# A change to a kernel

A Trainium2 kernel in Tile. Each change is traced through the code before it is run; then its result is given, and at the end why.

## The inputs

The reference program's inputs, by name, type and shape:

~~~text
L0_attn_x: float32 [4, 1024, 128]
L0_attn_Wz0: float32 [128, 128]
L0_attn_bz0: float32 [128]
L0_attn_Wh0: float32 [128, 128]
L0_attn_bh0: float32 [128]
L0_attn_Wz1: float32 [128, 128]
L0_attn_bz1: float32 [128]
L0_attn_Wh1: float32 [128, 128]
L0_attn_bh1: float32 [128]
L0_ffn_slot_init: float32 [64, 128]
L0_ffn_w1: float32 [256, 64]
L0_ffn_b1: float32 [64]
L0_ffn_w2: float32 [64, 64]
L0_ffn_b2: float32 [64]
L0_ffn_tau: float32 [1]
L0_ffn_Wih: float32 [384, 128]
L0_ffn_Whh: float32 [384, 128]
L0_ffn_bih: float32 [384]
L0_ffn_bhh: float32 [384]
L0_ffn_wq: float32 [128, 32]
L0_ffn_bq: float32 [32]
L0_ffn_wk: float32 [128, 32]
L0_ffn_bk: float32 [32]
L0_ffn_wv: float32 [128, 128]
L0_ffn_bv: float32 [128]
L0_ffn_ln_g: float32 [128]
L0_ffn_ln_b: float32 [128]
L0_ffn_wvp: float32 [128, 128]
L0_ffn_bvp: float32 [128]
L0_ffn_wo: float32 [128, 128]
L0_ffn_bo: float32 [128]
L1_attn_Wq: float32 [128, 128]
L1_attn_bq: float32 [128]
L1_attn_Wk: float32 [128, 128]
L1_attn_bk: float32 [128]
L1_attn_Wv: float32 [128, 128]
L1_attn_bv: float32 [128]
L1_attn_Wo: float32 [128, 128]
L1_attn_bo: float32 [128]
L1_attn_sample_idx: int32 [35]
L1_ffn_gate_w: float32 [2, 128]
L1_ffn_w1: float32 [2, 128, 512]
L1_ffn_b1: float32 [2, 512]
L1_ffn_w2: float32 [2, 512, 128]
L1_ffn_b2: float32 [2, 128]
L1_ffn_sw1: float32 [128, 512]
L1_ffn_sb1: float32 [512]
L1_ffn_sw2: float32 [512, 128]
L1_ffn_sb2: float32 [128]
L2_attn_Wq: float32 [128, 1024]
L2_attn_bq: float32 [1024]
L2_attn_Wk: float32 [128, 1024]
L2_attn_bk: float32 [1024]
L2_attn_Wv: float32 [128, 1024]
L2_attn_bv: float32 [1024]
L2_attn_Wo: float32 [1024, 128]
L2_attn_bo: float32 [128]
L2_ffn_router_w: float32 [8, 128]
L2_ffn_w13: float32 [8, 128, 512]
L2_ffn_w2: float32 [8, 256, 128]
L3_attn_norm_w: float32 [128]
L3_attn_skip_w: float32 [256, 128]
L3_attn_in_w: float32 [256, 128]
L3_attn_conv_w: float32 [256, 1, 4]
L3_attn_conv_b: float32 [256]
L3_attn_wd1: float32 [64, 256]
L3_attn_wd2: float32 [256, 64]
L3_attn_wd2_b: float32 [256]
L3_attn_wb: float32 [16, 256]
L3_attn_wc: float32 [16, 256]
L3_attn_A_log: float32 [256, 16]
L3_attn_W_D: float32 [256]
L3_attn_out_w: float32 [128, 256]
L3_ffn_Wr: float32 [128, 8]
L3_ffn_br: float32 [8]
L3_ffn_W1: float32 [8, 128, 512]
L3_ffn_b1: float32 [8, 512]
L3_ffn_W2: float32 [8, 512, 128]
L3_ffn_b2: float32 [8, 128]
~~~

## The kernel

This version passes the check below. Parts that the changes do not touch are left out, as marked.

~~~python
import math
from contextlib import ExitStack, nullcontext
from itertools import chain, islice
import numpy as np
import concourse.bass as bass
import concourse.tile as tile
from concourse import mybir
F32 = mybir.dt.float32
I32 = mybir.dt.int32
U32 = mybir.dt.uint32
AF = mybir.ActivationFunctionType
ALU = mybir.AluOpType
AX = mybir.AxisListType
B, T, D = 4, 1024, 128
P = 128
NC = T // P
EPS = 1e-5
NS, TOPK, DQ, DH = 64, 8, 32, 64
NH1, HD1, NU, NSAMP = 16, 8, 35, 35
HU = NH1 * NU
JR, NJ = 112, 5
HS = NSAMP + 1
HID1 = 512
NH2, HD2 = 16, 64
VW = HD2 + 1
# ... lines 26 to 30 left out
ND = DDELTA + 1 + 2 * NST
F3 = 512
TOP_P = 0.8
NEG = -3.0e38
SYNC = mybir.DependencyInfo(mybir.DependencyClass.Sync, mybir.DependencyReason.DATA)
def weave(*gens):
    gens = list(gens)
    while gens:
        for g in gens[:]:
            if next(g, gens) is gens:
                gens.remove(g)
class Net:
    def __init__(self, ctx, tc, io):
        self.tc, self.nc, self.io = tc, tc.nc, io
        nc = self.nc
        self.const = ctx.enter_context(tc.tile_pool(name="const", bufs=1))
        self.sm = ctx.enter_context(tc.tile_pool(name="small", bufs=2))
        c = self.const
        self.xN = [c.tile([P, NC, D], F32, name=f"xN{b}") for b in range(B)]
        self.xT = [c.tile([P, T], F32, name=f"xT{b}") for b in range(B)]
# ... lines 51 to 60 left out
        self.ones = c.tile([P, P], F32, name="ones")
        nc.vector.memset(self.ones, 1.0)
    def banks(self, **tags):
        ctx = ExitStack()
        self.psq = {
            t: ctx.enter_context(
                self.tc.tile_pool(name=f"ps_{t}", bufs=n, space=bass.MemoryType.PSUM)
            )
            for t, n in tags.items()
        }
        return ctx
    def bank(self, tag):
        return lambda shape, name: self.psb(tag, shape, name)
    def load(self, name, shape, pool=None, tag=None, eng=None):
        pool = pool or self.const
        t = pool.tile(shape, F32, name=f"sb_{name}", tag=tag or f"sb_{name}")
        src = self.io[name]
        (eng or self.nc.sync).dma_start(out=t, in_=src)
        return t
    def col(self, name, n=P, i=0):
        o = COLS[name][0] + i
        return self.cols[0:n, o : o + 1]
    def psb(self, tag, shape, name):
        free = int(np.prod(shape[1:]))
        p, o = self.psq[tag], 0
        if isinstance(p, tuple):
            p, o = p
        else:
            p = p.tile([P, 512], F32, name=name, tag=tag)
        v = p[0 : shape[0], o : o + free]
        if len(shape) == 3:
            v = v.rearrange("p (a b) -> p a b", b=shape[2])
        return v
    def mm(self, out, lhsT, rhs, start=True, stop=True):
        return self.nc.tensor.matmul(out=out, lhsT=lhsT, rhs=rhs, start=start, stop=stop)
    def tr(self, out, in_):
        n = in_.shape[0]
        self.nc.tensor.transpose(out, in_, self.ident[0:n, 0:n])
    def to_features(self, src, b, c0, g, ps=None):
        for c1 in range(0, g, 4):
            n = min(4, g - c1)
            pt = ps([P, n, P], "pt")
            for c in range(n):
                self.tr(pt[:, c, :], src[:, c1 + c, :])
            o = (c0 + c1) * P
            self.nc.scalar.copy(
                self.xT[b][:, o : o + n * P], pt.rearrange("p a b -> p (a b)")
            )
    def rsqrt(self, x, out, y, t):
        v = self.nc.vector
        i32 = mybir.dt.int32
        v.tensor_scalar(
            y.bitcast(i32), x.bitcast(i32), -0.5, float(0x5F375A86), ALU.mult, ALU.add
        )
        for k in range(3):
            v.tensor_mul(t, y, y)
            v.scalar_tensor_tensor(t, t, -0.5, x, ALU.mult, ALU.mult)
            v.scalar_tensor_tensor(out if k == 2 else y, t, 1.5, y, ALU.add, ALU.mult)
    def norm(self, *a, **k):
        for f in self.norm_parts(*a, **k):
            pass
    def norm_parts(self, pool, r, b, c0, g, last=False, ps=None, act=False, slow=False, rows=True):
        nc = self.nc
        st = self.sm.tile([P, g, 6], F32, name="ln_st")
        mv = ps([P, g, 2], "pmv") if act and "ff" in self.psq else self.sm.tile([P, g, 2], F32, name="ln_mv")
        for c in range(g):
            nc.vector.bn_stats(st[:, c, :], r[:, c, :])
        for c in range(g):
            nc.vector.bn_aggr(mv[:, c, :], st[:, c, :])
        if slow:
            yield
        rs = self.sm.tile([P, g], F32, name="ln_rs")
        sd = self.sm.tile([P, g], F32, name="ln_sd")
        sy = self.sm.tile([P, g], F32, name="ln_sy")
        st = self.sm.tile([P, g], F32, name="ln_t")
        nc.vector.tensor_single_scalar(sd, mv[:, :, 1], EPS, ALU.add)
        self.rsqrt(sd, rs, sy, st)
        if act:
            nm = self.sm.tile([P, g], F32, name="ln_nm")
            nc.vector.scalar_tensor_tensor(nm, mv[:, :, 0], -1.0, rs, ALU.mult, ALU.mult)
        if slow:
            yield
        for c in range(g):
            x = self.xN[b][:, c0 + c, :]
            if act:
                nc.scalar.activation(
                    x, r[:, c, :], AF.Identity, bias=nm[:, c : c + 1], scale=rs[:, c : c + 1]
                )
            else:
                nc.vector.tensor_scalar(
                    x, r[:, c, :], mv[:, c, 0:1], rs[:, c : c + 1], ALU.subtract, ALU.mult
                )
        x = self.xN[b][:, c0 : c0 + g, :]
        if last:
            nc.sync.dma_start(
                out=self.io["out"][b, c0 * P : (c0 + g) * P, :].rearrange(
                    "(c p) d -> p c d", p=P
                ),
                in_=x,
            )
        elif rows:
            yield
            if slow:
                yield
            self.to_features(x, b, c0, g, ps)
    def l0_load(self, pool):
        def ld(name, *shape):
            return self.load(name, list(shape), pool)
        return dict(
            w1=ld("w_slot1", P, 2, DH),
            w2=ld("w_slot2", DH + 1, NS),
            wg=ld("w_gru", P, 2, 3 * D),
            wa=ld("w_slota", P, 2 * DQ + 3 * D),
            rows=ld("slot_rows", NS, 3, D),
        )
    def l0_gru(self, b, ps, w, nb, wp):
# ... lines 177 to 180 left out
        for ly in range(2):
            hv = wp.tile([P, T], F32, name="gru_h", bufs=8)
            for h in range(2):
# ... lines 184 to 186 left out
                g = wp.tile([P, 512], F32, name="gru_g")
                nc.scalar.activation(g, ph, AF.Sigmoid, bias=self.col(f"bh{ly}"))
                nc.vector.scalar_tensor_tensor(
                    g, ph, nb[:, 2 + ly : 3 + ly], g, ALU.add, ALU.max
# ... lines 191 to 193 left out
                z = wp.tile([P, 512], F32, name="gru_z")
                nc.scalar.activation(z, pz, AF.Sigmoid, bias=self.col(f"bz{ly}"))
                a = wp.tile([P, 512], F32, name="gru_a")
                nc.scalar.activation(a, pz, AF.Sigmoid, bias=nb[:, ly : ly + 1], scale=-1.0)
                yield
                nc.gpsimd.tensor_mul(z, z, g)
                yield
                nc.vector.tensor_tensor_scan(
                    hv[:, s], a, z, hv[:, 511:512] if h else 0.5, ALU.mult, ALU.add
                )
                yield
            src = hv
        r = wp.tile([P, T], F32, name="gru_h", bufs=8).rearrange("p (c d) -> p c d", d=D)
        for h in range(2):
            c1 = 4 * h
            pt = ps([P, 4, P], "pt")
# ... lines 210 to 212 left out
            yield
            yield from self.norm_parts(wp, r[:, c1 : c1 + 4, :], b, c1, 4, ps=ps, act=True)
            yield
    def l0_slots(self, W, sp):
        nc = self.nc
        slots = sp.tile([P, NS], F32, name="slots")
        nc.sync.dma_start(out=slots, in_=self.io["slotT"])
        s2 = sp.tile([P, 2, NS], F32, name="slots2")
        nc.vector.tensor_copy(s2, slots[:, None, :].to_broadcast([P, 2, NS]))
        smean = sp.tile([P, 1], F32, name="smean")
        nc.vector.reduce_sum(smean, slots, AX.X)
        nc.vector.tensor_scalar_mul(smean, smean, 1.0 / NS)
        pb = self.psb("g0", [DH, 1], "pb")
        self.mm(pb, W["w1"][:, 1, :], smean)
        hb = sp.tile([DH, 1], F32, name="hb")
        nc.vector.tensor_add(hb, pb, self.col("s_b1", DH))
        rt = sp.tile([P, 1], F32, name="rt")
        nc.vector.tensor_scalar_mul(rt, self.col("tau"), -1.0)
        nc.vector.tensor_max(rt, rt, self.col("tau"))
        nc.vector.tensor_scalar_add(rt, rt, 0.1)
        nc.vector.reciprocal(rt, rt)
        brz = sp.tile([P, 3], F32, name="brz")
        for i in range(3):
# ... lines 236 to 239 left out
        W["alT"] = [sp.tile([NS + 1, T], F32, name=f"alT{b}") for b in range(B)]
        for b in range(B):
            nc.gpsimd.memset(W["alT"][b][NS : NS + 1, :], 1.0)
        W["siT"] = [sp.tile([P, 2, NS], F32, name=f"siT{i}") for i in range(2)]
        W["svo"] = [sp.tile([NS + 1, 2, D], F32, name=f"svo{i}") for i in range(2)]
        for i in range(2):
            nc.sync.dma_start(out=W["svo"][i][NS : NS + 1], in_=self.io["s_bo2"])
    def l0_route(self, b, ps, W, wp):
        nc, alT = self.nc, W["alT"][b]
        hT = wp.tile([DH + 1, T], F32, name="hT")
        nc.gpsimd.memset(hT[DH : DH + 1, :], 1.0)
        for h in range(2):
            s = slice(h * 512, h * 512 + 512)
            ph = ps([DH, 512], "ph")
            self.mm(ph, W["w1"][:, 0, :], self.xT[b][:, s])
            nc.scalar.activation(hT[0:DH, s], ph, AF.Gelu, bias=W["hb"])
        yield
        pl = ps([P, NC, NS], "pl")
        for k in range(NC):
            self.mm(pl[:, k, :], hT[:, k * P : (k + 1) * P], W["w2"])
        lg = wp.tile([P, NC, NS], F32, name="lg")
        nc.scalar.copy(lg, pl)
        top = wp.tile([P, NC, 8], F32, name="top")
        rep = wp.tile([P, NC, NS], F32, name="rep")
# ... lines 264 to 266 left out
        ex = wp.tile([P, NC, NS], F32, name="ex")
# ... lines 268 to 270 left out
        nc.vector.tensor_tensor(rep, rep, pl, ALU.not_equal)
        nc.scalar.activation(ex, ex, AF.Exp, scale=W["rt"])
        yield
        nc.vector.tensor_mul(ex, ex, rep)
        es = wp.tile([P, NC], F32, name="es")
        nc.vector.reduce_sum(es, ex, AX.X)
        nc.vector.reciprocal(es, es)
        al = wp.tile([P, NC, NS], F32, name="al")
        nc.gpsimd.tensor_mul(al, ex, es[:, :, None].to_broadcast([P, NC, NS]))
        yield
        dn = wp.tile([NS, 2], F32, name="dn2")
        for h in range(2):
            pt = ps([NS, 4, P], "pt")
# ... lines 284 to 295 left out
        rd = wp.tile([NS, 1], F32, name="rd")
        nc.vector.tensor_scalar(rd, dn[:, 0:1], dn[:, 1:2], 1e-8, ALU.add, ALU.add)
        nc.vector.reciprocal(rd, rd)
        si = wp.tile([NS, D], F32, name="si")
        nc.vector.tensor_scalar_mul(si, psi, rd)
        pt = ps([P, NS], "pt")
# ... lines 302 to 304 left out
    def l0_update(self, i, ps, W, wp):
        nc = self.nc
        N, BS = 2, 2 * NS
# ... lines 308 to 313 left out
        for j in range(2):
# ... lines 315 to 318 left out
            g = wp.tile([P, BS], F32, name=f"gate{j}")
# ... lines 320 to 327 left out
        nn = wp.tile([P, BS], F32, name="nn")
# ... lines 329 to 332 left out
        nc.scalar.activation(nn, nn, AF.Tanh, bias=self.col("bih", i=2))
        yield
        sn = wp.tile([P, N, NS], F32, name="sn")
# ... lines 336 to 341 left out
        for w, nm in ((wq, "s_bq"), (wk, "s_bk")):
            pq = ps([DQ, BS], "pq")
            self.mm(pq, w, snf)
            t = wp.tile([DQ, N, NS], F32, name=f"t_{nm}")
# ... lines 346 to 349 left out
        v = wp.tile([NS, N, D], F32, name="sv")
# ... lines 351 to 358 left out
        mx = wp.tile([NS, N], F32, name="smx")
        nc.vector.reduce_max(mx, psc, AX.X)
        at = wp.tile([NS, N, NS], F32, name="sat")
# ... lines 362 to 364 left out
        nc.scalar.activation(at, at, AF.Exp, scale=DQ**-0.5)
# ... lines 366 to 372 left out
        att = wp.tile([NS, N, NS], F32, name="satT")
        nc.vector.tensor_copy(att, pat)
        yield
        py = ps([NS, N, D], "py")
# ... lines 377 to 379 left out
        y = wp.tile([NS, N, D], F32, name="sy")
        nc.vector.tensor_copy(y, py)
        st = wp.tile([NS, N, 6], F32, name="sst")
        mv = wp.tile([NS, N, 2], F32, name="smv")
# ... lines 384 to 387 left out
        sd = wp.tile([NS, N], F32, name="ssd")
        sy = wp.tile([NS, N], F32, name="ssy")
        sq = wp.tile([NS, N], F32, name="ssq")
# ... lines 391 to 402 left out
        yT = wp.tile([P, BS], F32, name="syT")
# ... lines 404 to 407 left out
        svT = wp.tile([P, N, NS], F32, name="svT")
# ... lines 409 to 417 left out
    def l0_read(self, b, ps, W, wp, xd):
        nc = self.nc
        for h in range(2):
            r = wp.tile([P, 4, D], F32, name="slot_r")
# ... lines 422 to 437 left out
    def l1_load(self, cp):
        nc = self.nc
        w = self.load("w_sp", [P, 4, D], cp)
        c = dict(
            w=[w[:, i, :] for i in range(4)],
            bo=cp.tile([P, 1, D], F32, name="sp_bo"),
# ... lines 444 to 446 left out
            kT=[cp.tile([P, T], F32, name=f"kT{b}") for b in range(B)],
            mall=[cp.tile([P, NC, 2, NH1], F32, name=f"mall{i}") for i in range(2)],
            ix=[cp.tile([JR, 2, NJ], I32, name=f"ix{b}") for b in range(B)],
        )
        nc.sync.dma_start(out=c["bo"][:, 0, :], in_=self.io["sp_bo"].to_broadcast([P, D]))
        ii = cp.tile([P, NSAMP], I32, name="sidx_i")
        nc.sync.dma_start(out=ii, in_=self.io["sample_idx"].to_broadcast([P, NSAMP]))
        idx = cp.tile([P, NSAMP], F32, name="sidx")
        nc.vector.tensor_copy(idx, ii)
        wrap = cp.tile([P, NSAMP], F32, name="swrap")
        nc.vector.tensor_scalar(wrap, idx, 0.0, float(T), ALU.is_lt, ALU.mult)
        nc.vector.tensor_add(idx, idx, wrap)
        posi = cp.tile([P, NC], I32, name="posi")
        nc.gpsimd.iota(posi, pattern=[[P, NC]], base=0, channel_multiplier=1)
        pos = cp.tile([P, NC], F32, name="pos")
        nc.vector.tensor_copy(pos, posi)
        c["oh"] = cp.tile([P, NC, NSAMP], F32, name="onehot")
# ... lines 464 to 470 left out
    def l1_measure(self, b, ps, c, qp):
# ... lines 472 to 476 left out
        xs = qp.tile([P, NSAMP], F32, name="xs")
# ... lines 478 to 481 left out
        km = qp.tile([P, 1], F32, name="km")
        nc.vector.reduce_sum(km, pk[:, 0, :], AX.X)
        nc.vector.tensor_scalar_mul(km, km, -1.0 / NSAMP)
        kb = qp.tile([P, 8, NSAMP], F32, name="kb")
# ... lines 486 to 494 left out
        qT = qp.tile([P, T], F32, name="qT")
# ... lines 496 to 517 left out
    def l1_choose(self, i, ps, c, qp, ds):
        nc, BH = self.nc, 2 * NH1
        mall = c["mall"][i].rearrange("p k b h -> p k (b h)")
        mT = qp.tile([BH, T], F32, name="mT")
        for k0 in range(0, NC, 4):
            pt = ps([BH, 4, P], "pt")
# ... lines 524 to 527 left out
        iu = qp.tile([BH, 40], U32, name="iu")
        for j in range(0, NU, 8):
            t8 = qp.tile([BH, 8], F32, name="t8")
# ... lines 531 to 535 left out
        f = qp.tile([BH, 2, NU], F32, name="idf")
# ... lines 537 to 540 left out
        ii = qp.tile([BH, 2, NU], I32, name="idi")
# ... lines 542 to 550 left out
    def l1_values(self, b, ps, c, wp, orows):
        nc, wv = self.nc, c["w"][2]
        vN = wp.tile([P, NC, D], F32, name="vN")
        xm = wp.tile([P, 1], F32, name="xm")
        nc.vector.reduce_sum(xm, self.xT[b], AX.X)
        nc.vector.tensor_scalar_mul(xm, xm, 1.0 / T)
        xmb = wp.tile([P, P], F32, name="xmb")
# ... lines 558 to 560 left out
        vmr = wp.tile([P, 1, D], F32, name="vmr")
# ... lines 562 to 575 left out
    def l1_chosen(self, b, ps, c, wp, xd):
        nc = self.nc
        scale = HD1**-0.5
        wq, _, _, wo = c["w"]
        ix, kT = c["ix"][b], c["kT"][b]
        xg = wp.tile([JR, NJ, D], F32, name="xgs")
# ... lines 582 to 589 left out
        xsel = wp.tile([P, NJ, JR], F32, name="xsel")
        for j0, n in ((0, 3), (3, 2)):
            pt = ps([P, n, JR], "pt")
# ... lines 593 to 597 left out
        qs = wp.tile([P, NH1, NU], F32, name="qs")
# ... lines 599 to 617 left out
        for j in range(NJ):
            js = slice(j * JR, (j + 1) * JR)
            sc = []
            mx = wp.tile([JR, 2], F32, name="smx1")
# ... lines 622 to 626 left out
            nm = wp.tile([JR, 1], F32, name="snm1")
            nc.vector.tensor_scalar(nm, mx[:, 0:1], mx[:, 1:2], -scale, ALU.max, ALU.mult)
            e = wp.tile([JR, T], F32, name="esc", bufs=3)
            sm = wp.tile([JR, 2], F32, name="ssum")
# ... lines 631 to 640 left out
            rs = wp.tile([JR, 1], F32, name="srs")
            nc.vector.tensor_add(rs, sm[:, 0:1], sm[:, 1:2])
            nc.vector.reciprocal(rs, rs)
            eT = wp.tile([P, NC, JR], F32, name="eT", bufs=3)
            for k0 in range(0, NC, 4):
                pt = ps([P, 4, JR], "pt")
# ... lines 647 to 659 left out
            o4 = wp.tile([JR, 4, HD1], F32, name="o4")
# ... lines 661 to 663 left out
            o8 = wp.tile([JR, HD1], F32, name="o8", bufs=4)
# ... lines 665 to 677 left out
    def l1_project(self, b, ps, c, wp):
        nc, wo = self.nc, c["w"][3]
        v = c["v"][b]
        oL = wp.tile([P, NC, D], F32, name="oL")
# ... lines 682 to 684 left out
        for q in v["put"]:
            self.tc.add_manual_dep(i, q.name, SYNC, reason="any row may be in the tile")
        r = wp.tile([P, NC, D], F32, name="sp_r")
        nc.gpsimd.tensor_add(r, self.xN[b], c["bo"].to_broadcast([P, NC, D]))
        yield
        oT = wp.tile([P, T], F32, name="oT")
        for h in range(2):
            s = slice(4 * h, 4 * h + 4)
            pt = ps([P, 4, P], "pt")
# ... lines 694 to 710 left out
    def l1_ffn_load(self, pool):
        w = pool.tile([P, 3, HID1 + 4 * D], F32, name="wD")
        self.nc.sync.dma_start(out=w, in_=self.io["wD"])
        return w
    def l1_gate(self, cp):
        nc = self.nc
        g = self.load("gate_bc", [P, 2, P], cp)
        self.gd = cp.tile([P, P], F32, name="gate_d")
        nc.vector.tensor_sub(self.gd, g[:, 1, :], g[:, 0, :])
        self.bo1 = cp.tile([P, 1], F32, name="bo_sum")
        nc.vector.tensor_add(self.bo1, self.col("f_b2"), self.col("f_b2", i=1))
        nc.vector.tensor_add(self.bo1, self.bo1, self.col("f_sb2"))
    def l1_ffn(self, b, ps, pso, w, wp):
        nc = self.nc
        NK = HID1 // P
        for h in range(2):
            r = wp.tile([P, 4, D], F32, name="ff_r")
# ... lines 728 to 730 left out
            x1 = wp.tile([P, 512], F32, name="x1")
            nc.vector.scalar_tensor_tensor(x1, pg, 0.0, x, ALU.is_gt, ALU.mult)
            x0 = wp.tile([P, 512], F32, name="x0")
            nc.vector.scalar_tensor_tensor(x0, pg, 0.0, x, ALU.is_le, ALU.mult)
            po = None
            for f, xin in enumerate((x, x0, x1)):
                hs = []
                for k in range(NK):
                    ph = ps([P, 512], "ph")
                    self.mm(ph, w[:, f, k * P : (k + 1) * P], xin)
                    ht = wp.tile([P, 512], F32, name="ht", bufs=8)
# ... lines 742 to 757 left out
            yT = wp.tile([P, 512], F32, name="yT")
            nc.scalar.activation(yT, po, AF.Identity, bias=self.bo1)
            pt = ps([P, 4, P], "pt")
# ... lines 761 to 765 left out
            yield
    def relu(self, out, in_, bias, k):
        if k % 2:
            self.nc.vector.tensor_scalar(out, in_, bias, 0.0, ALU.add, ALU.max)
        else:
            self.nc.scalar.activation(out, in_, AF.Relu, bias=bias)
    def front(self, ctx, w0, W, d, dp):
        tc = self.tc
        names = lambda n, s: [dp.tile(s, F32, name=f"{n}{b}", bufs=1) for b in range(B)]
        xd, orows = names("xd", [T, D]), names("orows", [T, D])
        ds = [dp.tile([2, 2, HU], I32, name=f"ds{i}", bufs=1) for i in range(2)]
        nb = self.const.tile([P, 4], F32, name="nbz")
# ... lines 778 to 780 left out
        with ExitStack() as right:
            with ExitStack() as left:
                sp = left.enter_context(tc.tile_pool(name="slot1", bufs=1))
                wp = left.enter_context(tc.tile_pool(name="slot2", bufs=2))
                with self.banks(g0=2, g1=2, g2=2, g3=2), tc.tile_pool(name="gru", bufs=4) as gp:
# ... lines 786 to 791 left out
                cp = right.enter_context(tc.tile_pool(name="spc", bufs=1, side="right"))
                qp = right.enter_context(tc.tile_pool(name="spq", bufs=2, side="right"))
# ... lines 794 to 806 left out
            sp = right.enter_context(tc.tile_pool(name="sp2", bufs=2, side="right"))
# ... lines 808 to 817 left out
            fp = ctx.enter_context(tc.tile_pool(name="ff1", bufs=2))
# ... lines 819 to 825 left out
    def l2_attn_load(self, cp):
        w = cp.tile([P, 4 * FK2], F32, name="wE")
        self.nc.sync.dma_start(out=w, in_=self.io["wE"])
        self.c2 = dict(
# ... lines 830 to 835 left out
            bv=cp.tile([P, FK2], F32, name="bv_bc"),
            bo=cp.tile([P, 1, D], F32, name="bo_bc"),
# ... lines 838 to 840 left out
    def l2_attn(self, load, dispatch, moe):
        nc, tc = self.nc, self.tc
        NQ = 2
        with ExitStack() as ctx:
            wp = ctx.enter_context(tc.tile_pool(name="cos", bufs=2))
# ... lines 846 to 853 left out
            for t, n in dict(pj=2, po0=1, po1=1, pr=1).items():
                self.psq[t] = ctx.enter_context(
                    tc.tile_pool(name=f"ps_{t}", bufs=n, space=bass.MemoryType.PSUM)
                )
            two = ctx.enter_context(
                tc.tile_pool(name="ps_two", bufs=1, space=bass.MemoryType.PSUM)
            )
            for t in (("pa0", "m0"), ("pa1", "m1"), ("kp", "mo")):
                v = two.tile([P, 512], F32, name="_".join(t))
# ... lines 863 to 869 left out
            def early(moe):
                if "done" not in self.m2["st"][1]:
                    for k in range(1):
                        next(moe)
            ctx.enter_context(tc.manual_schedule(engines={mybir.EngineType.PE}))
            for t in range(-2, n + 4):
# ... lines 876 to 897 left out
                if 0 <= t < n:
                    self.l2_out(units[t])
                    if t % NP2 == NP2 - 1:
                        Q = units[t]["Q"]
# ... lines 902 to 910 left out
    def l2_tiles(self, Q, prev):
        wp = self.c2["wp"]
        Q["st"] = wp.tile([P, NP2, 2, 2 * VW], F32, name="state")
        Q["next"] = None
        if prev is not None and prev["b"] == Q["b"]:
            prev["next"] = Q["st"]
        Q["o"] = wp.tile([P, 2, FK2], F32, name="co")
        Q["v"] = [wp.tile([P, NH2, 2, VW], F32, name="cv2", bufs=4) for c in range(2)]
        if Q["q"] % 2 == 0:
            Q["r"] = wp.tile([P, 4, D], F32, name="cr")
        else:
            Q["r"] = prev["r"]
    def l2_values(self, Q):
        nc, c2 = self.nc, self.c2
        wp = c2["wp"]
        for c in range(2):
            v1 = wp.tile([P, NH2, VW], F32, name="cv1")
# ... lines 928 to 951 left out
    def l2_project(self, u):
        nc, c2 = self.nc, self.c2
        hp = u["hp"]
        p = self.psb("pj", [P, 2, 2 * P], "pqk")
        for i, nm in enumerate(("q", "k")):
            self.mm(p[:, i, :], c2[f"w{nm}"][:, hp * P : (hp + 1) * P], u["Q"]["x"])
        for i, nm in enumerate(("q", "k")):
            u[nm] = c2["wp"].tile([P, 2 * P], F32, name=f"r_{nm}", bufs=4)
            self.beat = nc.scalar.activation(
                u[nm], p[:, i, :], AF.Relu, bias=self.col(f"c_b{nm}", i=hp)
            ).ins
    def l2_keys(self, u):
        last = 2 if u["Q"]["next"] is not None else 1
        pk = self.psb("kp", [P, 2, P], "pkt")
        for c in range(last):
            self.tr(pk[:, c, :], u["k"][:, c * P : (c + 1) * P])
        u["kN"] = self.c2["wp"].tile([P, 2, P], F32, name="kN")
        self.nc.scalar.copy(u["kN"][:, 0:last, :], pk[:, 0:last, :])
    HALF = (slice(0, HD2), slice(HD2, P))
    def l2_sums(self, u):
        nc, Q, hp = self.nc, u["Q"], u["hp"]
        st, nst = Q["st"], Q["next"]
# ... lines 974 to 988 left out
    def l2_scores(self, u):
# ... lines 990 to 996 left out
        u["a"] = self.c2["wp"].tile([P, 2, 2, P], F32, name="a")
# ... lines 998 to 1030 left out
    def l2_out(self, u):
        nc, Q, hp, wp = self.nc, u["Q"], u["hp"], self.c2["wp"]
        trig, po = self.c2["trig"], u["po"]
        num = wp.tile([P, 2, 2, VW], F32, name="num")
        for i in range(2):
            for c in range(2):
                k = Q["c0"] + c
                t = wp.tile([P, VW], F32, name="nsin", bufs=4)
# ... lines 1039 to 1044 left out
        dn = wp.tile([P, 2, 2, 1], F32, name="dn")
# ... lines 1046 to 1052 left out
    def l2_project_out(self, Q):
# ... lines 1054 to 1060 left out
        for c in range(2):
            for k0 in range(0, FK2 // P, 4):
                oT = c2["wp"].tile([P, 4, P], F32, name="coT")
# ... lines 1064 to 1081 left out
    def router(self, wp, b, w, bias=None, ps=None, c0=0, n=NC):
        nc = self.nc
        tile = lambda i, *m: wp.tile([P, n, *m], F32, name=f"rt_{i}")
# ... lines 1085 to 1098 left out
        m = wp.tile([P, n], F32, name="rt_m")
# ... lines 1100 to 1122 left out
    def l2_ffn_load(self):
        self.jle = self.load("c_jle", [P, NE, NE])
        self.wmr = self.load("m_router", [P, NE])
    def l2_rows(self, keep, md, dp):
# ... lines 1127 to 1137 left out
        zero = md.tile([P, D], F32, name="zero", tag="cmt")
        nc.vector.memset(zero, 0.0)
        for st in self.m2["st"]:
            st["rows"] = dp.tile([NT2 * P, D], F32, name=f"xrows{st['b']}", bufs=1)
# ... lines 1142 to 1145 left out
    def prefix(self, wp, t, n, name):
        nc = self.nc
        k = 1
        while k < n:
            u = wp.tile(list(t.shape), F32, name=f"{name}{k}")
            nc.vector.tensor_copy(u[:, 0:k, :], t[:, 0:k, :])
            nc.vector.tensor_add(u[:, k:n, :], t[:, k:n, :], t[:, 0 : n - k, :])
            t, k = u, 2 * k
        return t
    def l2_dispatch(self, b):
        nc, m2 = self.nc, self.m2
        wp, st = m2["md"], m2["st"][b]
# ... lines 1158 to 1161 left out
        sel = wp.tile([P, NC, NE], F32, name="sel2")
# ... lines 1163 to 1168 left out
        cnt = wp.tile([P, 2, NC, NE], F32, name="cnt")
        nc.vector.tensor_copy(cnt.rearrange("p i c e -> p i (c e)"), pp)
        before, tot = cnt[:, 0], cnt[:, 1]
        yield
        inc = self.prefix(wp, tot, NC, "inc")
        cmp = wp.tile([P, NE, NC], F32, name="cmp")
# ... lines 1175 to 1180 left out
        nt = wp.tile([P, NE, 1], F32, name="nt")
        nc.vector.reduce_sum(nt[:, :, 0], cmp, AX.X)
        end = self.prefix(wp, nt, NE, "tend")
        base = wp.tile([P, NE], F32, name="base")
        nc.vector.tensor_sub(base, end[:, :, 0], nt[:, :, 0])
        yield
        off = wp.tile([P, NC, NE], F32, name="off")
# ... lines 1188 to 1197 left out
        cmt = wp.tile([P, NT2, NE], F32, name="cmt")
# ... lines 1199 to 1204 left out
        et = wp.tile([P, NT2], F32, name="et")
        nc.vector.reduce_sum(et, cmt, AX.X)
        st["eti"] = m2["keep"].tile([P, NT2], I32, name="eti", bufs=4)
# ... lines 1208 to 1210 left out
        sm = wp.tile([P, NC], F32, name="sm2")
        st["dest"], st["wts"] = [], []
        for k in range(2):
            s = wp.tile([P, NC, NE], F32, name=f"ch{k}")
            nc.vector.tensor_single_scalar(s, rank, k + 1.0, ALU.is_equal)
            m = wp.tile([P, NC, NE], F32, name="chm")
            nc.vector.tensor_mul(m, s, off)
            d = wp.tile([P, NC], F32, name="chd")
            nc.vector.reduce_sum(d, m, AX.X)
            di = m2["keep"].tile([P, NC], I32, name=f"di{k}", bufs=4)
# ... lines 1221 to 1223 left out
            v = m2["keep"].tile([P, NC], F32, name=f"wt{k}", bufs=4)
# ... lines 1225 to 1232 left out
        for c in range(NC):
            for k in range(2):
# ... lines 1235 to 1245 left out
                self.tc.add_manual_dep(i, self.beat.name, SYNC, reason="spread out")
# ... lines 1247 to 1249 left out
        st["out"] = m2["dp"].tile([NT2 * P, D], F32, name="yrows")
# ... lines 1251 to 1283 left out
    def l2_load_rows(self, u, units, i, wp):
        j, n, st = u["j"], u["n"], u["st"]
        xg = wp.tile([P, 4, D], F32, name="xg", bufs=2)
        i = self.nc.sync.dma_start(
            out=xg[:, 0:n, :],
            in_=st["rows"][j * P : (j + n) * P, :].rearrange("(j p) d -> p j d", p=P),
        ).ins
        for q in st["put"]:
            self.tc.add_manual_dep(i, q.name, SYNC, reason="any row may be in the tile")
        u["xg"] = xg
    def l2_weights(self, u, wp):
        nc, m2 = self.nc, self.m2
        with self.tc.issue_after(m2["wl"][-2]) if len(m2["wl"]) > 1 else nullcontext():
            e = nc.sync.value_load(
                u["st"]["eti"][0:1, u["j"] : u["j"] + 1], min_val=0, max_val=(NE - 1) * WF2
            )
        u["w"] = wp.tile([P, WF2], F32, name="wx", bufs=4)
        m2["wl"].append(
            nc.sync.dma_start(
                out=u["w"], in_=self.io["wF"].rearrange("p e f -> p (e f)")[:, bass.ds(e, WF2)]
            ).ins
        )
    def l2_load_tile(self, u, units, i, wp):
        j, n = u["j"], u["n"]
        if j % 4 == 0:
            pt = self.psb(self.mtags["t"], [P, n, P], "pt")
            for k in range(n):
                self.tr(pt[:, k, :], u["xg"][:, k, :])
            u["xT"] = wp.tile([P, 4, P], F32, name="xgT")
            self.nc.scalar.copy(u["xT"][:, 0:n, :], pt)
        else:
            u["xT"] = units[i - 1]["xT"]
    def l2_hidden(self, u, wp):
# ... lines 1317 to 1319 left out
        sg = wp.tile([P, 2, P], F32, name="sg")
        u["h"] = wp.tile([P, I2], F32, name="mh")
# ... lines 1322 to 1336 left out
    def l2_expert_out(self, u, units, i, wp):
        j, n = u["j"], u["n"]
        py = self.psb(self.mtags["o"], [P, D], "py")
        for k in range(2):
            self.mm(
# ... lines 1342 to 1347 left out
        u["ys"] = ys = wp.tile([P, 4, D], F32, name="ys") if j % 4 == 0 else units[i - 1]["ys"]
# ... lines 1349 to 1356 left out
    def l2_combine(self, st, wp):
        nc, b = self.nc, st["b"]
        yg = {}
        def gather(h, c):
            if c == 0:
                yg[h] = wp.tile([P, 2, 4, D], F32, name="yg", bufs=1)
# ... lines 1363 to 1372 left out
        for h in range(2):
# ... lines 1374 to 1378 left out
            for c in range(4):
                i = 4 * h + c
                for k in range(2):
                    nc.scalar.activation(
                        y[:, k, c, :], y[:, k, c, :], AF.Copy, scale=st["wts"][k][:, i : i + 1]
                    )
                yield
            acc = wp.tile([P, 4, D], F32, name="m_acc", bufs=1)
            nc.vector.tensor_add(acc, y[:, 0], self.xN[b][:, 4 * h : 4 * h + 4, :])
            nc.vector.tensor_add(acc, acc, y[:, 1])
            yield
            yield from self.norm_parts(wp, acc, b, 4 * h, 4, ps=self.bank("ff"), act=True, slow=True, rows=False)
        st["done"] = True
    def l3_load(self):
        return dict(
            wskip=self.load("s_in", [P, 2, E3]),
            we=self.load("s_e", [P, 2, ND + D]),
            wd2=self.load("s_d2", [DDELTA + 1, E3]),
            br=self.load_row("h_br", NE),
            wr=self.load("h_router", [P, NE]),
            b2=self.load("h_b2", [NE, D]),
        )
    def load_row(self, name, n):
        t = self.const.tile([P, n], F32, name=f"sb_{name}")
        self.nc.sync.dma_start(out=t, in_=self.io[name].to_broadcast([P, n]))
        return t
    def l3(self, w3, moe, fp):
        nc, tc, c = self.nc, self.tc, self.const
        aneg = c.tile([P, 2 * NST], F32, name="aneg")
        o = COLS["A_log"][0]
        nc.scalar.activation(aneg, self.cols[:, o : o + 2 * NST], AF.Exp)
        nc.vector.tensor_scalar_mul(aneg, aneg, -1.0)
        o, n = COLS["conv_w"][0], 2 * KCONV + 2
        cw = c.tile([P, n], F32, name="cw")
        nc.vector.tensor_scalar_mul(cw, self.cols[:, o : o + n], 0.5)
        c3 = self.c3
        neg1 = c.tile([P, 1], F32, name="neg1")
        nc.vector.memset(neg1, -1.0)
        c3.update(w3, aneg=aneg, cw=cw, neg1=neg1)
        halves = [dict(b=b, h=h) for b in range(B) for h in range(2)]
        for i, u in enumerate(halves):
            u["prev"] = halves[i - 1] if u["h"] else None
        while "done" not in self.m2["st"][0]:
            next(moe)
        for f in self.l3_prepare(halves[0]):
            next(moe)
        work = self.l3_experts(fp)
        c3["todo"] = []
        end = iter(())
        for i, u in enumerate(halves):
            nxt = iter(())
            if i + 1 < len(halves):
                if halves[i + 1]["h"] == 0:
                    while "done" not in self.m2["st"][halves[i + 1]["b"]]:
                        next(moe)
                nxt = self.l3_prepare(halves[i + 1])
            for f in self.l3_scan(u):
                next(end, None)
                next(nxt, None)
                busy = next(moe, moe) is not moe
                if i == 0:
                    for k in range(1):
                        next(moe, None)
                for k in range(3 if busy else 4):
                    next(work)
                for v in c3["todo"]:
                    v["age"] += 1
            for f in chain(end, nxt):
                pass
            end = chain(self.l3_sum(u), self.l3_finish(u))
        for f in end:
            next(work)
        c3["all"] = True
        for f in work:
            pass
    def l3_experts(self, fp):
        c3 = self.c3
        heads, self.wh = [], {}
        def others():
            while len(heads) < 2 and c3["todo"] and ("all" in c3 or c3["todo"][0]["age"] > 3):
                heads.append((c3["todo"].pop(0), []))
            return heads[1:]
        i = 0
        while True:
            others()
            if "all" in c3 and c3["banks"]:
                c3["banks"].close()
                c3["banks"] = None
                c3["ctx"].enter_context(self.banks(ff=8))
            if heads:
                u = heads[0]
                if not u[1]:
                    yield from self.l3_ffn_head(*u, fp)
                yield from self.l3_ffn(*u, i, fp, others)
                heads.pop(0)
                i += NE
            elif "all" in c3:
                return
            else:
                yield
    def l3_weights(self, i, wp):
        if i < 2 * B * NE:
            self.wh[i] = w = wp.tile([P, F3 + 4 * D], F32, name="wh", bufs=3)
            self.nc.sync.dma_start(out=w, in_=self.io["wH"][:, i % NE, :])
    def l3_pools(self, ctx):
        tc = self.tc
        sp = ctx.enter_context(tc.tile_pool(name="ssm", bufs=1))
        wp = ctx.enter_context(tc.tile_pool(name="ssm2", bufs=2))
        dp = ctx.enter_context(
            tc.tile_pool(name="ssmd", bufs=2, space=bass.MemoryType.DRAM)
        )
        banks = ctx.enter_context(self.banks(y0=1, y1=1, da=2, ff=4))
        self.mtags = dict(t="ff", h=("ff",), o="ff")
        self.c3 = dict(sp=sp, wp=wp, dp=dp, ctx=ctx, banks=banks)
    def l3_prepare(self, u):
        nc, c3, b, h = self.nc, self.c3, u["b"], u["h"]
        sp, wp, dp = c3["sp"], c3["wp"], c3["dp"]
        wdb = c3["we"][:, :, 0:ND]
        sq = sp.tile([P, 4, D], F32, name="sq3", tag="s1")
        ms = wp.tile([P, 4], F32, name="ms3")
        for k in range(4):
            nc.scalar.activation(
                sq[:, k, :], self.xN[b][:, 4 * h + k, :], AF.Square, accum_out=ms[:, k : k + 1]
            )
        yield
        my = wp.tile([P, 4], F32, name="my3")
        mt = wp.tile([P, 4], F32, name="mt3")
        nc.vector.tensor_scalar(ms, ms, 1.0 / D, EPS, ALU.mult, ALU.add)
        self.rsqrt(ms, ms, my, mt)
        for k in range(4):
            nc.scalar.activation(
                sq[:, k, :], self.xN[b][:, 4 * h + k, :], AF.Copy, scale=ms[:, k : k + 1]
            )
        yield
        pt = self.psb("ff", [P, 4, P], "pt")
        for k in range(4):
            self.tr(pt[:, k, :], sq[:, k, :])
        xnT = wp.tile([P, 512], F32, name="xnT")
        nc.scalar.activation(
            xnT, pt.rearrange("p a b -> p (a b)"), AF.Copy, scale=self.col("norm_w")
        )
        yield
        K1 = KCONV - 1
        tail = wp.tile([P, 2, K1], F32, name="tail") if h == 0 else u["prev"]["tail"]
        u["tail"] = tail
        xs = wp.tile([P, 2, 512], F32, name="xs3")
        for ec in range(2):
            p = self.psb("ff", [P, 512], "pxe")
            self.mm(p, c3["wskip"][:, 1, ec * P : (ec + 1) * P], xnT)
            xc = sp.tile([P, 512], F32, name="xc", tag="s1")
            i = 2 * KCONV + ec
            w = [c3["cw"][:, j : j + 1] for j in range(ec * KCONV, (ec + 1) * KCONV)]
            bias = c3["cw"][:, i : i + 1]
            o = K1 if h else 0
            nc.vector.tensor_scalar(xc[:, o:], p[:, o:], w[K1], bias, ALU.mult, ALU.add)
            if h:
                nc.vector.scalar_tensor_tensor(
# ... lines 1536 to 1541 left out
            if h == 0:
                nc.vector.tensor_scalar(
                    tail[:, ec, :], p[:, 512 - K1 :], w[0], bias, ALU.mult, ALU.add
                )
                for d in range(K1 - 1, 0, -1):
# ... lines 1547 to 1554 left out
        db = sp.tile([ND, 512], F32, name="db1", tag="s2")
        rows = dp.tile([2 * NST, 512], F32, name="rows")
        p = self.psb("ff", [ND, 512], "pdb")
        for ec in range(2):
            self.mm(p, wdb[:, ec, :], xs[:, ec, :], ec == 0, ec == 1)
        nc.scalar.activation(db, p, AF.Identity, bias=self.col("one64", ND))
        nc.sync.dma_start(out=rows, in_=db[DDELTA + 1 : ND, :])
        yield
        dl = wp.tile([P, 2, 512], F32, name="dl")
        ud = wp.tile([P, 2, 512], F32, name="ud")
        us = sp.tile([P, 2, 512], F32, name="sp_u")
        v = sp.tile([P, 2, 512], F32, name="sp_w")
        p2 = []
        for ec in range(2):
            p2.append(self.psb("ff", [P, 512], f"pd{ec}"))
            self.mm(p2[ec], c3["wd2"][:, ec * P : (ec + 1) * P], db[0 : DDELTA + 1, :])
            nc.scalar.activation(us[:, ec, :], p2[ec], AF.Abs)
            nc.vector.tensor_single_scalar(dl[:, ec, :], p2[ec], 0.0, ALU.max)
        nc.scalar.activation(us, us, AF.Exp, scale=-1.0)
        nc.scalar.activation(v, us, AF.Identity, bias=self.ones[:, 0:1])
        for ec in range(2):
            nc.scalar.activation(p2[ec], v[:, ec, :], AF.Identity, bias=c3["neg1"])
        nc.scalar.activation(v, v, AF.Ln)
        yield
# ... lines 1579 to 1586 left out
    def l3_scan(self, u):
        nc, c3, b, h = self.nc, self.c3, u["b"], u["h"]
        sp, wp, aneg = c3["sp"], c3["wp"], c3["aneg"]
        wout = c3["we"][:, :, ND:]
        xnT, xs, dl, ud, rows = (u[k] for k in ("xnT", "xs", "dl", "ud", "rows"))
        carry = wp.tile([P, 2, NST], F32, name="carry") if h == 0 else u["prev"]["carry"]
# ... lines 1593 to 1595 left out
        def add(n, hc):
            if not py:
                py.extend(self.psb(f"y{ec}", [P, 512], f"pys{ec}") for ec in range(2))
                u["first"] = n
            for ec in range(2):
                self.mm(py[ec], self.ident, hc[:, ec, :], n == u["first"], n == NST - 1)
        u["add"] = add
        for n in range(NST):
            bc = []
            for i, nm in enumerate(("bn", "cn")):
                t = wp.tile([P, 1, 512], F32, name=nm, bufs=4)
# ... lines 1607 to 1611 left out
            db = wp.tile([P, 2, 512], F32, name="db", bufs=4)
            nc.gpsimd.tensor_mul(db, ud, bc[0])
            for ec in range(2):
                j = ec * NST + n
                da = self.psb("da", [P, 512], "da")
                nc.scalar.activation(da, dl[:, ec, :], AF.Exp, scale=aneg[:, j : j + 1])
                nc.vector.tensor_tensor_scan(
                    db[:, ec, :],
                    da,
                    db[:, ec, :],
                    carry[:, ec, n : n + 1] if h else 0.0,
                    ALU.mult,
                    ALU.add,
# ... lines 1625 to 1627 left out
            hc = wp.tile([P, 2, 512], F32, name="hc", bufs=4)
            nc.gpsimd.tensor_mul(hc, db, bc[1])
            if n % 2 and b > 0:
                hc0 = sums.pop()[1]
                nc.gpsimd.dma_start(out=hc0, in_=hc, accum_op=ALU.add)
                sums.append((n, hc0, n + 2))
            else:
                sums.append((n, hc, n + 2))
            for k in range(2):
                if sums and sums[0][2] <= n:
                    add(*sums.pop(0)[0:2])
            yield
    def l3_sum(self, u):
        while u["sums"]:
            u["add"](*u["sums"].pop(0)[0:2])
            if u["sums"]:
                yield
        for ec in range(2):
            x = u["xs"][:, ec, :]
            self.nc.vector.scalar_tensor_tensor(
                x, x, self.col("W_D", i=ec), u["py"][ec], ALU.mult, ALU.add
            )
    def l3_finish(self, u):
        nc, c3, b, h = self.nc, self.c3, u["b"], u["h"]
        sp, wp = c3["sp"], c3["wp"]
        ff = lambda s, n: self.psb("ff", s, n)
        wout = c3["we"][:, :, ND:]
        yt = u["xs"]
        for ec in range(2):
            p = ff([P, 512], "psk")
            self.mm(p, c3["wskip"][:, 0, ec * P : (ec + 1) * P], u["xnT"])
            t = sp.tile([P, 512], F32, name="th")
            nc.scalar.activation(t, p, AF.Tanh, scale=0.5)
            nc.vector.scalar_tensor_tensor(p, t, 1.0, p, ALU.add, ALU.mult)
            nc.vector.scalar_tensor_tensor(
                yt[:, ec, :], yt[:, ec, :], 0.5, p, ALU.mult, ALU.mult
            )
            yield
        po = ff([P, 4, D], "po")
        for k in range(4):
            for ec in range(2):
# ... lines 1669 to 1675 left out
        r = sp.tile([P, 4, D], F32, name="ss_r", tag="s2")
# ... lines 1677 to 1689 left out
        u["gt"] = sp.tile([P, n, NE], F32, name="gt", bufs=8)
# ... lines 1691 to 1693 left out
    def l3_ffn_head(self, u, head, wp):
        nc, c3, h = self.nc, self.c3, u["h"]
        ff = lambda s, n: self.psb("ff", s, n)
        acc = wp.tile([P, 4, D], F32, name="h_acc")
# ... lines 1698 to 1701 left out
        gT = wp.tile([NE, 4, P], F32, name="gT", bufs=1)
# ... lines 1703 to 1709 left out
    def l3_ffn(self, u, head, i0, wp, others):
        nc, c3, b, h, gt, acc = self.nc, self.c3, u["b"], u["h"], u["gt"], head[0]
        ff = lambda s, n: self.psb("ff", s, n)
        NK = F3 // P
        x = self.xT[b][:, h * 512 : h * 512 + 512]
        ahead = None
        for e in range(NE):
# ... lines 1717 to 1722 left out
            for k in range(NK):
                ph = ff([P, 512], "ph")
                self.mm(ph, w[:, k * P : (k + 1) * P], x)
                ht = wp.tile([P, 512], F32, name="hh", bufs=6)
# ... lines 1727 to 1759 left out
_COLS = [
# ... lines 1761 to 1770 left out
COLS, NCOLS = {}, 0
# ... lines 1772 to 1792 left out
    def parts(w):
        return w.reshape(-1, P, w.shape[-1]).transpose(1, 0, 2)
# ... lines 1795 to 1880 left out
def program(tc, io):
    with ExitStack() as ctx:
        n = Net(ctx, tc, io)
        wd, w0 = ExitStack(), ExitStack()
        wdp = wd.enter_context(tc.tile_pool(name="wd", bufs=1))
        W = n.l0_load(w0.enter_context(tc.tile_pool(name="w0", bufs=1)))
        d = n.l1_ffn_load(wdp)
        dp = ctx.enter_context(
            tc.tile_pool(name="rows", bufs=2, space=bass.MemoryType.DRAM)
        )
        with ExitStack() as ff:
            last = n.front(ff, w0, W, d, dp)
            keep = ctx.enter_context(tc.tile_pool(name="moek", bufs=1, side="right"))
            mt = ctx.enter_context(tc.tile_pool(name="moet", bufs=2, side="right"))
            w2 = ExitStack()
            n.l2_attn_load(w2.enter_context(tc.tile_pool(name="w2", bufs=1, side="right")))
# ... lines 1897 to 1899 left out
        def load():
            n.l2_ffn_load()
            later.update(n.l3_load())
            n.l2_rows(keep, md, dp)
        moe = n.l2_ffn(mt)
        with w2:
            md = w2.enter_context(tc.tile_pool(name="moed", bufs=1, side="right"))
            n.l2_attn(load, n.l2_dispatch, moe)
        n.l3_pools(ctx)
        fp = ctx.enter_context(tc.tile_pool(name="top", bufs=2, side="right"))
        n.l3(later, moe, fp)
def kernel(**inputs):
# ... lines 1912 to 1915 left out
    io = {
        k: nc.dram_tensor(f"in_{k}", v.shape, mybir.dt.from_np(v.dtype), kind="ExternalInput").ap()
        for k, v in arrays.items()
    }
    io["out"] = nc.dram_tensor("out_0", (B, T, D), F32, kind="ExternalOutput").ap()
# ... lines 1921 to 1925 left out
~~~

## The check

Each version is built for the chip and then run in the instruction-level simulator with its race detector on. The run must end, and the outputs must be finite and agree with the reference within bounds. A version can fail by a data race, a semaphore race, a deadlock, NaN or inf, wrong values, a read of memory that it has not written, or a refusal by the build. The simulator fills memory that was never written with NaN and refuses most reads of bytes that still belong to an earlier tile. Tile gives a tile its slot at its first write; tiles of one tag take their slots in the order in which the code first writes them, while other ready work may be reordered; a deadlock over slots is found when the kernel is built.

## Change 1, to the kernel above

~~~diff
--- before.py
+++ after.py
@@ -58,6 +58,8 @@
             if b == 0:
                 self.wgru = self.load("wA", [P, 4, P])
                 self.cols = self.load("cols", [P, NCOLS])
+        self.epsc = c.tile([P, 1], F32, name="epsc")
+        nc.vector.memset(self.epsc, EPS)
         self.ones = c.tile([P, P], F32, name="ones")
         nc.vector.memset(self.ones, 1.0)
     def banks(self, **tags):
@@ -106,16 +108,20 @@
             self.nc.scalar.copy(
                 self.xT[b][:, o : o + n * P], pt.rearrange("p a b -> p (a b)")
             )
-    def rsqrt(self, x, out, y, t):
+    def rsqrt(self, x, out, y, t, yp=None):
         v = self.nc.vector
         i32 = mybir.dt.int32
-        v.tensor_scalar(
-            y.bitcast(i32), x.bitcast(i32), -0.5, float(0x5F375A86), ALU.mult, ALU.add
-        )
-        for k in range(3):
-            v.tensor_mul(t, y, y)
+        for w in (y, yp):
+            if w is not None:
+                v.tensor_scalar(
+                    w.bitcast(i32), x.bitcast(i32), -0.5, float(0x5F376908), ALU.mult, ALU.add
+                )
+        for k, c in enumerate((1.50087896, 1.50000057)):
+            v.tensor_mul(t, y, y if yp is None else yp)
             v.scalar_tensor_tensor(t, t, -0.5, x, ALU.mult, ALU.mult)
-            v.scalar_tensor_tensor(out if k == 2 else y, t, 1.5, y, ALU.add, ALU.mult)
+            if k == 0 and yp is not None:
+                v.scalar_tensor_tensor(yp, t, c, y, ALU.add, ALU.mult)
+            v.scalar_tensor_tensor(out if k else y, t, c, y, ALU.add, ALU.mult)
     def norm(self, *a, **k):
         for f in self.norm_parts(*a, **k):
             pass
@@ -131,10 +137,14 @@
             yield
         rs = self.sm.tile([P, g], F32, name="ln_rs")
         sd = self.sm.tile([P, g], F32, name="ln_sd")
-        sy = self.sm.tile([P, g], F32, name="ln_sy")
-        st = self.sm.tile([P, g], F32, name="ln_t")
-        nc.vector.tensor_single_scalar(sd, mv[:, :, 1], EPS, ALU.add)
-        self.rsqrt(sd, rs, sy, st)
+        if act and "ff" in self.psq:
+            nc.scalar.activation(sd, mv[:, :, 1], AF.Sqrt, bias=self.epsc)
+            nc.vector.reciprocal(rs, sd)
+        else:
+            sy = self.sm.tile([P, g], F32, name="ln_sy")
+            t = self.sm.tile([P, g], F32, name="ln_t")
+            nc.vector.tensor_single_scalar(sd, mv[:, :, 1], EPS, ALU.add)
+            self.rsqrt(sd, rs, sy, t)
         if act:
             nm = self.sm.tile([P, g], F32, name="ln_nm")
             nc.vector.scalar_tensor_tensor(nm, mv[:, :, 0], -1.0, rs, ALU.mult, ALU.mult)
@@ -1501,10 +1511,8 @@
                 sq[:, k, :], self.xN[b][:, 4 * h + k, :], AF.Square, accum_out=ms[:, k : k + 1]
             )
         yield
-        my = wp.tile([P, 4], F32, name="my3")
-        mt = wp.tile([P, 4], F32, name="mt3")
-        nc.vector.tensor_scalar(ms, ms, 1.0 / D, EPS, ALU.mult, ALU.add)
-        self.rsqrt(ms, ms, my, mt)
+        nc.scalar.activation(ms, ms, AF.Sqrt, bias=self.epsc, scale=1.0 / D)
+        nc.vector.reciprocal(ms, ms)
         for k in range(4):
             nc.scalar.activation(
                 sq[:, k, :], self.xN[b][:, 4 * h + k, :], AF.Copy, scale=ms[:, k : k + 1]
~~~

### Trace

1. The hunks, in order.
 - `__init__`: adds `self.epsc`, a [P, 1] F32 tile in the `const` pool, and a VectorE memset of it to EPS.
 - `rsqrt`: new optional `yp`, a new seed constant, two refinement trips instead of three, and two new additive constants.
 - `norm_parts`: where `act and "ff" in self.psq`, a ScalarE Sqrt from `mv` plus a VectorE reciprocal replace the tags `ln_sy`/`ln_t` and the integer seed; otherwise the old path runs with `t` in place of the rebound `st`.
 - `l3_prepare`: `my3` and `mt3` go, and Sqrt plus reciprocal work in place on `ms3`.

2. `epsc`. The name `c` is `self.const` where the hunk lands, because the next line still uses it: `self.ones = c.tile([P, P], F32, name="ones")`. The tile has its own name, hence its own tag, in a `bufs=1` pool, so nothing else takes its slot. Its cost is a few bytes per partition. The memset precedes every reader in code order, and Tile tracks the read-after-write from VectorE to ScalarE. Passing a whole [P, 1] tile as `bias=` is the form already used in `bias=self.bo1`. This closes.

3. `rsqrt`, control flow with `yp=None`. The loop `for w in (y, yp)` seeds only `y`.
 - Trip k=0, c=1.50087896: `t = y*y`, `t = -0.5*t*x`, and the `yp` branch is skipped. `out if k else y` gives `y`, so `y = (t + c)*y`.
 - Trip k=1, c=1.50000057: the same products, and the final write goes to `out`.
 
 `out` is therefore always written, and `t` and `y` are written before they are read. Is there a caller for which `out` aliases `x`? In trip 1 the last read of `x` is in the second instruction, before the write of `out`, so an alias would be harmless. The call inside `l0_update` is left out; the four leading parameters keep their order, so a four-argument call still binds.

4. `rsqrt`, values. Do two trips suffice?
 - The seed's relative error is about 3.4 %.
 - A plain Newton step gives a relative error of about -1.5e², at worst about -1.75e-3. Adding 0.00087896 centres that to about ±0.88e-3.
 - The second step gives at worst about -1.5 × (0.88e-3)² = -1.16e-6, and adding 0.57e-6 centres that to about ±0.6e-6.
 
 Is the seed arithmetic exact? VectorE computes in fp32, as the Trainium skill states of integer operands beyond 2^24. A value near 1.6e9 is rounded to multiples of 128, so the constant's last byte 08 is lost. That disturbs the seed by roughly 128/2^23 = 1.5e-5 relative, small against 3.4 %. The two trips end within a few fp32 units, far below an ordinary output tolerance.

5. `norm_parts`, which branch runs. `mv` is a PSUM tile exactly when `act and "ff" in self.psq`. The new condition is the same expression, but it is evaluated after a possible `yield` under `slow`. Could `self.psq` change in between, so that `mv` and the branch disagree? Even then both branches accept either memory: ScalarE and VectorE each read SBUF or PSUM, and `sd` is SBUF in both. A disagreement changes only which formula is used.

6. The new Sqrt's operands.
 - `nc.scalar.activation(sd, mv[:, :, 1], AF.Sqrt, bias=self.epsc)` reads [P, g] fp32 at a step of 2 elements, starting 4 bytes into the tile, which is element-aligned.
 - The output is [P, g] fp32 in SBUF, and the bias is one value per partition. Scale defaults to one, as in the existing Identity activation with `bias=self.bo1`.
 - The result is sqrt(var + 1e-5).
 - `nc.vector.reciprocal(rs, sd)` turns that into the earlier meaning of `rs`. The Trainium skill prescribes this kind of split, away from the Rsqrt function; reciprocal and square root commute for a positive argument.
 - Variance is non-negative, so the argument is at least about 1e-5 and no NaN or zero divide arises.

7. PSUM sharing. VectorE's `bn_aggr` writes the bank of `mv`, ScalarE now reads it, and VectorE reads it again for `nm`. The skill warns that two engines in one bank and quadrant collide, reads included. Is there an unordered pair? `nm` needs `rs`, `rs` needs `sd`, and `sd` comes from the Sqrt, so VectorE's read of `mv[:, :, 0]` follows ScalarE's by data. The Sqrt follows `bn_aggr` by data on the same tile. Every `psb` tile takes 512 fp32, a whole bank, so no other live tile shares it. The chain is ordered end to end.

8. Slots and deadlock. The last reader of `mv` is still the `nm` line, at the same place between the same yields, so each `ff` bank is held over the same code span. `ln_rs` and `ln_sd` are still first written in the same relative order with two buffers, and `ln_sy` and `ln_t` lose users. Can ScalarE sit behind something that waits for this bank? The manual schedule names only `EngineType.PE`; a TensorE write waiting for an `ff` slot does not hold the ScalarE Sqrt, whose inputs are a finished `bn_aggr` and a constant. No later-in-code instruction is newly needed by an earlier one, so no cycle is made.

9. The else branch. `t = self.sm.tile([P, g], F32, name="ln_t")` keeps the old tag, and the call is `rsqrt(sd, rs, sy, t)`. The former rebinding of `st` ended the use of the statistics tile, and nothing after it in the printed function reads `st`. This path still serves `l0_gru`, which passes `act=True`, whenever its bank set has no `ff`: `self.banks(g0=2, g1=2, g2=2, g3=2)`.

10. `l3_prepare`. Four Square activations fill all four columns of `ms` through `accum_out`. Then `activation(ms, ms, AF.Sqrt, bias=self.epsc, scale=1.0 / D)` computes sqrt(ms/128 + 1e-5), since ScalarE applies scale before bias. That is the same argument as the removed `tensor_scalar(ms, ms, 1.0 / D, EPS, ALU.mult, ALU.add)`. It is elementwise in place with equal access patterns, and the reciprocal is likewise. The Copy activations then use `scale=ms[:, k : k + 1]` as before. The order ScalarE, VectorE, ScalarE is a tracked data chain. Removing `my3` and `mt3` frees space and leaves no dangling name.

11. Activation tables. Sqrt belongs to a set of its own in the skill's table, and a missing set would give wrong values silently, but the compiler places a load before each activation that needs one. The limit is eight sets per NEFF. The printed functions are Sigmoid, Gelu, Tanh, Exp, Ln, Abs, Square, Relu, Identity, Copy and now Sqrt. On the skill's grouping these need about five sets. Functions in omitted lines cannot be counted, so a small doubt stays. Frequent switches cost time only.

12. Accuracy downstream. Sqrt was measured at up to 58 ULP, near 7e-6 relative. Such an error scales a whole row by one common factor, which barely disturbs comparisons within a row. Top-k near ties in routing could flip, but fp32 matmul rounding already sets a comparable noise level. No definite failure follows.

13. Weighing. No race, unwritten read, slot cycle or illegal operand was found. The riskiest new access is the ScalarE read of `mv` in PSUM between two VectorE uses; the chain `sd` → `rs` → `nm` closes it. The residue is discrete selection sensitivity and the unseen `l0_update` call. The forecast is a pass.

Verdict before the run: it passes the check (chance of passing: 88 in 100).

### Result

The version passed the check.

## Why change 1 passed

A near version was refused by the build:

~~~text
AssertionError: tensor_tensor: in0 and in1 cannot both be in PSUM; an instruction reads at most one non-scalar input from PSUM (copy one to SBUF first)
  line 1913, in program: n.l3(later, moe, fp)
  line 1428, in l3: for f in self.l3_prepare(halves[0]):
  line 1511, in l3_prepare: self.rsqrt(ms, ms, pt[:, 0, 0:4], pt[:, 0, 4:8])
  line 116, in rsqrt: v.tensor_mul(t, y, y)
~~~

From that version to this one (the hunks that bear on the fault; 2 others are left out):

~~~diff
--- before.py
+++ after.py
@@ -107,14 +109,18 @@
                 self.xT[b][:, o : o + n * P], pt.rearrange("p a b -> p (a b)")
             )
-    def rsqrt(self, x, out, y, t):
+    def rsqrt(self, x, out, y, t, yp=None):
         v = self.nc.vector
         i32 = mybir.dt.int32
-        v.tensor_scalar(
-            y.bitcast(i32), x.bitcast(i32), -0.5, float(0x5F375A86), ALU.mult, ALU.add
-        )
-        for k in range(3):
-            v.tensor_mul(t, y, y)
+        for w in (y, yp):
+            if w is not None:
+                v.tensor_scalar(
+                    w.bitcast(i32), x.bitcast(i32), -0.5, float(0x5F376908), ALU.mult, ALU.add
+                )
+        for k, c in enumerate((1.50087896, 1.50000057)):
+            v.tensor_mul(t, y, y if yp is None else yp)
             v.scalar_tensor_tensor(t, t, -0.5, x, ALU.mult, ALU.mult)
-            v.scalar_tensor_tensor(out if k == 2 else y, t, 1.5, y, ALU.add, ALU.mult)
+            if k == 0 and yp is not None:
+                v.scalar_tensor_tensor(yp, t, c, y, ALU.add, ALU.mult)
+            v.scalar_tensor_tensor(out if k else y, t, c, y, ALU.add, ALU.mult)
     def norm(self, *a, **k):
         for f in self.norm_parts(*a, **k):
@@ -123,12 +129,5 @@
         nc = self.nc
         st = self.sm.tile([P, g, 6], F32, name="ln_st")
-        if act and "ff" in self.psq:
-            mv = ps([P, 4, g], "pmv")
-            sy, t = mv[:, 2, :], mv[:, 3, :]
-            mv = mv[:, 0:2, :].rearrange("p k g -> p g k")
-        else:
-            mv = self.sm.tile([P, g, 2], F32, name="ln_mv")
-            sy = self.sm.tile([P, g], F32, name="ln_sy")
-            t = self.sm.tile([P, g], F32, name="ln_t")
+        mv = ps([P, g, 2], "pmv") if act and "ff" in self.psq else self.sm.tile([P, g, 2], F32, name="ln_mv")
         for c in range(g):
             nc.vector.bn_stats(st[:, c, :], r[:, c, :])
@@ -139,6 +138,12 @@
         rs = self.sm.tile([P, g], F32, name="ln_rs")
         sd = self.sm.tile([P, g], F32, name="ln_sd")
-        nc.vector.tensor_single_scalar(sd, mv[:, :, 1], EPS, ALU.add)
-        self.rsqrt(sd, rs, sy, t)
+        if act and "ff" in self.psq:
+            nc.scalar.activation(sd, mv[:, :, 1], AF.Sqrt, bias=self.epsc)
+            nc.vector.reciprocal(rs, sd)
+        else:
+            sy = self.sm.tile([P, g], F32, name="ln_sy")
+            t = self.sm.tile([P, g], F32, name="ln_t")
+            nc.vector.tensor_single_scalar(sd, mv[:, :, 1], EPS, ALU.add)
+            self.rsqrt(sd, rs, sy, t)
         if act:
             nm = self.sm.tile([P, g], F32, name="ln_nm")
@@ -1507,7 +1512,6 @@
             )
         yield
-        pt = self.psb("ff", [P, 4, P], "pt")
-        nc.vector.tensor_scalar(ms, ms, 1.0 / D, EPS, ALU.mult, ALU.add)
-        self.rsqrt(ms, ms, pt[:, 0, 0:4], pt[:, 0, 4:8])
+        nc.scalar.activation(ms, ms, AF.Sqrt, bias=self.epsc, scale=1.0 / D)
+        nc.vector.reciprocal(ms, ms)
         for k in range(4):
             nc.scalar.activation(
~~~

The easiest place to break was the scratch for the inverse square root. In the near version `norm_parts` (with `ff` banks) took `sy` and `t` from the PSUM tile, and `l3_prepare` passed `pt[:, 0, 0:4]` and `pt[:, 0, 4:8]`. `rsqrt` then ran `v.tensor_mul(t, y, y)` with both inputs in PSUM. The builder's message states the deciding rule: an instruction reads at most one non-scalar input from PSUM. The reported call is the one in `l3_prepare`.

This version keeps that line legal. `l3_prepare` no longer calls `rsqrt`: `activation(ms, ms, AF.Sqrt, bias=self.epsc, scale=1.0 / D)` and `reciprocal(ms, ms)` work in SBUF. In `norm_parts` the `ff` branch uses Sqrt into `sd`, then `reciprocal(rs, sd)`, and only the `else` branch calls `rsqrt`, with `sy` and `t` from `self.sm`. `v.tensor_mul(t, y, y if yp is None else yp)` still multiplies `y` by itself there, but `y` is SBUF.

In the `ff` branch of `norm_parts` one VectorE instruction still reads PSUM: the `nm` instruction takes `mv[:, :, 0]` beside SBUF `rs`, which is within the rule; the Sqrt reads `mv[:, :, 1]` on ScalarE as its only tensor input. The Trainium skill says a second PSUM input to VectorE reads as zeros without an error on trn2, so the refusal guards against a real fault. The near version on a chip: not run.

The trace in hindsight. The forecast was right. Steps 6, 7 and 10 decided it: Sqrt and reciprocal into SBUF, and the ordered `sd`, `rs`, `nm` chain. No step counted PSUM inputs per VectorE instruction, the limit the near version broke.

Step 7 is false in "Every `psb` tile takes 512 fp32, a whole bank": `if isinstance(p, tuple): p, o = p` returns a slice at an offset in an existing tile, and tag pairs such as `("pa0", "m0")` share one [P, 512] tile. The conclusion stands for the `ff` pool of `l3_pools`, which allocates a new [P, 512] tile per call.

Steps 3 and 11 rested partly on left-out lines: the `l0_update` call and the unseen functions. The pass settles for the simulator that the call builds, and that precision and selection stay within bounds.

To carry over. When VectorE scratch moves between SBUF and PSUM, count the PSUM tensor inputs of each instruction that uses it, including one tile passed as both inputs; more than one is refused (pointer scalars and the inputs of `max_index` and `match_replace` do not count).
